# A change to a kernel

A Trainium2 kernel in raw Bass. Each change is traced through the code before it is run; then its result is given, and at the end why.

## The inputs

From the reference program:

~~~python
kernel_name = 'mk_macaron_d1_jaxref_r4_fe6fb5'
~~~

The reference program's inputs, by name, type and shape:

~~~text
L0_attn_u: float32 [2, 1024, 512]
L0_attn_W_in: float32 [2320, 512]
L0_attn_conv_w: float32 [1280, 1, 4]
L0_attn_conv_b: float32 [1280]
L0_attn_dt_bias: float32 [16]
L0_attn_A_log: float32 [16]
L0_attn_D: float32 [16]
L0_attn_norm_w: float32 [1024]
L0_attn_W_out: float32 [512, 1024]
L0_ffn_W_router: float32 [512, 8]
L0_ffn_We_gate: float32 [8, 512, 352]
L0_ffn_We_up: float32 [8, 512, 352]
L0_ffn_We_down: float32 [8, 352, 512]
L0_ffn_Ws_gate: float32 [512, 704]
L0_ffn_Ws_up: float32 [512, 704]
L0_ffn_Ws_down: float32 [704, 512]
~~~

## The kernel

This version passes the check below. Parts that the changes do not touch are left out, as marked.

~~~python
import concourse.bass as bass
from concourse import mybir
P = 128
D = 512
KD = D // P
TOK = 2048
NT = TOK // P
NB = 4
TB = NT // NB
BATCH = 2
BPB = NB // BATCH
TPB = NT // BATCH
NE = 8
FE = 352
NS = 2
# ... lines 16 to 21 left out
SJ = NS * NB // 2
# ... lines 23 to 29 left out
TILES = [(2 * BIG + t // 3, 1) if t % 3 == 2 else (2 * (t - t // 3), 2) for t in range(NTL)]
STEPS = [(j, a) for j, (_, count) in enumerate(TILES) for a in range(count)]
assert len(STEPS) == SLOTS and sorted(s + a for s, c in TILES for a in range(c)) == list(range(SLOTS))
# ... lines 33 to 43 left out
NF = len(FCH)
HEADS = 16
HD = 64
DI = HEADS * HD
KI = DI // P
NCH = 10
TAPS = 4
# ... lines 51 to 61 stand in the diff
class Chain:
    def __init__(self, eng, sem):
        self.eng, self.sem, self.count, self.turn = eng, sem, 0, 0
    def mark(self, ins):
        ins.then_inc(self.sem, 1)
        self.count += 1
    def join(self):
        self.eng.wait_ge(self.sem, self.turn + self.count)
    def step(self, ins):
        self.mark(ins)
        self.join()
    def enter(self, i, per_turn):
        self.turn, self.start, self.per_turn = i * per_turn, self.count, per_turn
    def leave(self, turns):
        assert self.count - self.start == self.per_turn, self.count - self.start
        self.count += (turns - 1) * self.per_turn
        self.turn = 0
# ... lines 79 to 84 stand in the diff
    def sb(name, shape, dt=F):
        return nc.alloc_sbuf_tensor(name, shape, dt)
    def sem(name):
        return nc.alloc_semaphore(name)
    def each(ap, n):
        return ap.rearrange("p (a o) -> p a o", o=1).broadcast_to([P, ap.shape[1], n])
    def some(ap, n):
        return ap.rearrange("p (o a) -> p o a", o=1).broadcast_to([P, n, ap.shape[1]])
    X = sb("X", [P, NT, D])
    ident = sb("ident", [P, P])
# ... lines 95 to 113 left out
    r_sum = sb("r_sum", [P, NT, NE], B16)
# ... lines 115 to 122 left out
    stri_b = sb("stri_b", [P, P], B16)
    cw = sb("cw", [P, NCH, TAPS + 1])
    hp = sb("hp", [P, 3 * HEADS])
    nw = sb("nw", [P, KI])
    negA = sb("negA", [P, HEADS])
    tri = sb("tri", [P, P])
# ... lines 129 to 135 stand in the diff
        def place(name, shape, dt=F):
            size = {F: 4, R: 4, U32: 4, B16: 2, F16: 2}[dt]
            for n in shape[1:]:
# ... lines 139 to 147 left out
    d_lo[0] = ff("d_lo0", [P, NF, D], R)
# ... lines 149 to 153 left out
    d_hi = ff("d_hi", [P, 2, NF, D], R)
    for m in range(1, RING):
        d_lo[m] = ff(f"d_lo{m}", [P, NF, D], R)
# ... lines 157 to 160 left out
    gate = ff("gate", [P, 2, D])
    hT = ff("hT", [P, 2, NF, D], R)
    xn = ff("xn", [P, NT, D])
    xs0 = ff("xs0", [P, 2, KD, D], R)
    xs1 = ff("xs1", [P, 2, KD, D], R)
    xs = [xs0, xs1]
    xn_at, xs0_at, xs1_at = (t[:].tensor.manual_sbuf_range[0] for t in (xn, xs0, xs1))
# ... lines 168 to 177 left out
    assert r_out[:].tensor.manual_sbuf_range[1] <= r_idx[:].tensor.manual_sbuf_range[0]
    assert r_in[:].tensor.manual_sbuf_range[1] <= r_cmp[:].tensor.manual_sbuf_range[0]
    oh_lo = nc.alloc_sbuf_tensor_at("oh_lo", [P, OHB, OHN, P], F16, offset=r_a[:].tensor.manual_sbuf_range[0])
    oh_hi = nc.alloc_sbuf_tensor_at("oh_hi", [P, OHB, OHN, SLOTS], F16, offset=oh_lo[:].tensor.manual_sbuf_range[1])
    assert oh_hi[:].tensor.manual_sbuf_range[1] <= 229376
    XG = 6
    xg = nc.alloc_sbuf_tensor_at("xg", [P, XG, D], F, offset=xn_at)
    yg = nc.alloc_sbuf_tensor_at("yg", [P, 2, TOPK, D], F, offset=xn_at + 8 * D * 2)
    ys = nc.alloc_sbuf_tensor_at("ys", [P, 2, 2, D], F, offset=xs0_at)
    xgT = nc.alloc_sbuf_tensor_at("xgT", [P, 2, 2, KD, P], R, offset=xs0_at + 8 * D * 2)
    mx = placer(arena)
    NQ = TB * HEADS
    zs = mx("zs", [P, TB, DI])
    wo = mx("wo", [P, 2, KI, D], R)
    xc = mx("xc", [P, NCH, D])
    y = mx("y", [P, 2, DI])
    L = mx("L", [P, HEADS, P])
    GB = mx("GB", [P, 2 * P])
    Bt = GB[:, P:2 * P]
    xdt = mx("xdt", [P, DI])
    xw = mx("xw", [P, DI])
    xD = mx("xD", [P, DI])
    dtT = xD[0:HEADS, 0:D]
    ysq = mx("ysq", [P, DI], B16)
    d_x = mx("d_x", [P, NQ])
    d_e = mx("d_e", [P, NQ])
    d_z = mx("d_z", [P, NQ])
    d_q = mx("d_q", [P, NQ])
# ... lines 206 to 212 stand in the diff
    xn_m = acc
    yT = mx("yT", [P, 2, KI, P], R)
    wdt_raw = mx("wdt_raw", [P, KD, HEADS])
    wdt = mx("wdt", [P, 2, KD, HEADS], R)
    halo = mx("halo", [P, NCH, TAPS - 1])
    ssq = mx("ssq", [P, 2])
    rs = mx("rs", [P, 2])
    aparts = mx("aparts", [P, 3, NQ], B16)
# ... lines 221 to 226 stand in the diff
    pre = mx_x("pre", [P, 2, TAPS - 1 + D])
    place_of = lambda t: t[:].tensor.manual_sbuf_range
# ... lines 229 to 235 stand in the diff
    s_x = [sem(f"s_x{b}") for b in range(NB)]
    s_const = sem("s_const")
    c_pool = sem("c_pool")
    c_dve = sem("c_dve")
# ... lines 240 to 244 left out
    s_bf = sem("s_bf")
# ... lines 246 to 307 left out
    m_raw = [sem(f"m_raw{q}") for q in range(2)]
    m_whi = sem("m_whi")
    m_wlo = sem("m_wlo")
    m_cp = sem("m_cp")
    m_pre = sem("m_pre")
# ... lines 313 to 317 left out
    m_dx = sem("m_dx")
    m_de = sem("m_de")
    m_ap = sem("m_ap")
    m_cs = sem("m_cs")
    m_ncs = sem("m_ncs")
# ... lines 323 to 329 stand in the diff
    m_Bt = sem("m_Bt")
    m_xdt = sem("m_xdt")
    m_xD = sem("m_xD")
    m_xw = sem("m_xw")
    m_C = sem("m_C")
    m_yc = sem("m_yc")
    m_yd = sem("m_yd")
    m_M = sem("m_M")
    m_D = sem("m_D")
    m_Sd = sem("m_Sd")
    m_S = sem("m_S")
    m_E = sem("m_E")
    m_yi = sem("m_yi")
    m_yg = sem("m_yg")
    m_sq = sem("m_sq")
    m_rs = sem("m_rs")
    m_F = sem("m_F")
    m_yhi = sem("m_yhi")
    m_ylo = sem("m_ylo")
    m_out = sem("m_out")
    m_res = sem("m_res")
# ... lines 351 to 361 left out
    def wait_residual(eng, k):
# ... lines 363 to 366 left out
        elif k:
            eng.wait_ge(m_res, nm * NT)
    def loop_waits(eng, i):
        def after(s, n, each_turn, unit=1):
            if n <= 0:
                return
            eng.wait_ge(s, (i * each_turn + n) * unit)
        def settle(*sems):
            for s, each_turn in sems:
                eng.wait_ge(s, i * each_turn + each_turn)
        return after, settle
    block = nc.Block()
    with block:
        @block.sync
        def _(sp):
            def load_x(b):
                sp.dma_start(X[:, b * TB:(b + 1) * TB, :], x[:, b * TB:(b + 1) * TB, :]).then_inc(s_x[b], 16)
            load_x(0)
            for dst, src in ((wr, w_router), (cw, conv), (hp, heads), (nw, norm_w)):
                sp.dma_start(dst[:], src).then_inc(s_const, 16)
            def ffn(k):
                nf, nm = phase_counts(k)
                def load_piece(piece, e, s):
                    ds = bass.ds(e, 1)
                    to, arrived = raw_at[piece][s % RING][:], f_raw[piece][s % RING]
                    if piece == 0:
                        sp.dma_start(to, w_gate[ds].rearrange("o p c n -> p (o c) n")).then_inc(arrived, 16)
                    elif piece == 1:
                        sp.dma_start(to, w_up[ds].rearrange("o p c n -> p (o c) n")).then_inc(arrived, 16)
# ... lines 396 to 400 left out
                def used(piece, s):
                    if s < NS:
                        if piece < 2:
                            sp.wait_ge(f_gu, (nf * JOBS + (s + 1) * SJ // NS) * NF)
                        else:
                            sp.wait_ge(f_dn, (nf * 2 * SJ + (s + 1) * SJ // NS) * TB)
                    else:
                        sp.wait_ge((e_g, e_u, t_dn)[piece], nf * SLOTS + LAST[s - NS] + 1)
                def load(piece, s):
# ... lines 410 to 415 left out
                    else:
                        first, count = TILES[s - NS]
                        at = first + count - 1
                        load_piece(piece, sp.value_load(slot_e[0:1, at:at + 1], min_val=0, max_val=NE - 1), s)
                for piece in range(3):
                    if k and piece < 2:
                        sp.wait_ge(m_yg, nm * NT - 2 + piece)
                    elif k:
                        wait_residual(sp, k)
# ... lines 425 to 432 left out
                for b in range(NB):
                    sp.wait_ge(n_xn, nf * NT + (b + 1) * TB)
                    sp.dma_start(token_x[b * TB * P:(b + 1) * TB * P, :].rearrange("(a p) n -> p a n", p=P),
                                 xn[:, b * TB:(b + 1) * TB]).then_inc(d_xn, 16)
                sp.wait_ge(n_slot, 2 * (nf + 1))
# ... lines 438 to 440 left out
            def mixer(k):
                nf, _ = phase_counts(k)
                sp.wait_ge(t_dn, nf * SLOTS)
                sp.wait_ge(t_tp, nf * SLOTS)
                sp.wait_ge(b_tp, nf * 2 * TB)
                sp.dma_start(zs[:], w_out.rearrange("a p k n -> p a (k n)")).then_inc(m_wo_raw, 16)
# ... lines 447 to 461 stand in the diff
            shared, routed = nf * 2 * SJ * TB, nf * TOPK * NT
            def store(first, tiles):
                sp.dma_start(out[:, first:first + tiles, :], X[:, first:first + tiles, :]).then_inc(s_out, 16)
            sp.wait_ge(f_acc, shared - SJ * TB)
            for b in range(2):
                sp.wait_ge(g_add, routed - TOPK * (NT - (b + 1) * TB))
                store(b * TB, TB)
            sp.wait_ge(g_add, routed)
            sp.wait_ge(f_acc, shared - TB)
            store((2 + SECOND[2]) * TB, TB)
            for a in range(TB):
                sp.wait_ge(f_acc, shared - TB + a + 1)
                store((2 + SECOND[3]) * TB + a, 1)
            sp.wait_ge(s_out, (3 + TB) * 16)
        @block.gpsimd
        def _(pool):
            own = Chain(pool, c_pool)
            slot_rows = lambda c: bass.IndirectOffsetOnAxis(ap=slots[:, c:c + 1], axis=0)
# ... lines 480 to 489 left out
            own.mark(pool.memset(ident[:], 0.0))
            own.mark(pool.memset(tri[:], 1.0))
# ... lines 492 to 501 left out
            def ffn(k):
# ... lines 503 to 510 left out
                for b in range(NB):
                    if b or not nm:
                        pool.wait_ge(n_var, nf * NB + b + 1 - nm)
# ... lines 514 to 526 left out
                pool.wait_ge(d_xn, (nf + 1) * NB * 16)
# ... lines 528 to 546 left out
            def mixer(k):
# ... lines 548 to 552 left out
                pool.tensor_tensor(w_hl[:, 0, 1], w_raw[:, 0], w_hl[:, 0, 0].bitcast(F), ALU.subtract).then_inc(m_wlo, 1)
                for piece in range(2):
                    pool.wait_ge(m_wo_hi, piece + 1)
                    pool.tensor_tensor(wo[:, 1, 2 * piece:2 * piece + 2], zs[:, piece].rearrange("p (k n) -> p k n", k=2),
                                       wo[:, 0, 2 * piece:2 * piece + 2].bitcast(F), ALU.subtract).then_inc(m_wo_lo0, 1)
                pool.wait_ge(g_add, nf * TOPK * NT)
                def turn(i):
                    after, settle = loop_waits(pool, i)
                    pool.tensor_tensor(S[:, 0], zero[:].broadcast_to([P, DI]), zero[:].broadcast_to([P, DI]), ALU.add)\
                        .then_inc(m_zero, 1)
                    def unit_lo(w):
                        after(m_whi, w + 1, BPB * NWU)
                        pool.tensor_tensor(w_hl[:, w % 2, 1], w_raw[:, w % 2], w_hl[:, w % 2, 0].bitcast(F),
                                           ALU.subtract).then_inc(m_wlo, 1)
                    def rms(n):
# ... lines 568 to 571 left out
                        pool.tensor_tensor(rs[:, it], rs[:, it], mhalf[:, 0:1], ALU.pow).then_inc(m_rs, 1)
                    for j in range(BPB):
# ... lines 574 to 578 left out
                        for q in range(TB):
# ... lines 580 to 592 left out
                            pool.tensor_tensor(xw[:].rearrange("p (h d) -> p h d", d=HD),
                                               xdt[:].rearrange("p (h d) -> p h d", d=HD),
                                               each(wd[:, hq], HD), ALU.mult).then_inc(m_xw, 1)
# ... lines 596 to 599 left out
                            pool.tensor_tensor(y[:, n % 2], y[:, n % 2], xD[:], ALU.add).then_inc(m_yd, 1)
                            after(m_yi, n + 1, TPB)
                            after(m_z, 8 * (j + 1), 8 * BPB)
                            pool.tensor_tensor(y[:, n % 2], y[:, n % 2], zs[:, q], ALU.mult).then_inc(m_yg, 1)
# ... lines 604 to 612 left out
        def _(act):
# ... lines 614 to 616 left out
            def split_hi(dst, src, signal):
                act.activation(dst, src, ACT.Copy).then_inc(signal, 1)
            def norm_w_out(chunks):
                act.wait_ge(m_wo_raw, 16)
                for c in chunks:
                    w = zs[:, c // 2, c % 2 * D:(c % 2 + 1) * D]
                    act.activation(w, w, ACT.Copy, scale=nw[:, c:c + 1]).then_inc(m_wo_n, 1)
# ... lines 624 to 626 left out
            def ffn(k):
# ... lines 628 to 639 left out
                def x_copy(t):
# ... lines 641 to 644 left out
                    act.activation(tmpT[t % 2][:], bank[5 + t % 3][:], ACT.Copy).then_inc(n_cp, 1)
# ... lines 646 to 672 left out
                def result(n):
                    j, a = STEPS[n]
                    first, count = TILES[j]
# ... lines 676 to 679 left out
                    act.activation(ys[:, q, a], bank[Y + n % 2][:], ACT.Copy).then_inc(t_y, 1)
# ... lines 681 to 689 left out
                for job in range(SJ):
# ... lines 691 to 702 left out
                    if job == 0:
                        act.wait_ge(n_sh, nf + 1)
                        act.activation(r_b[:], r_a[:], ACT.Exp).then_inc(n_ex, 1)
# ... lines 706 to 740 left out
            def mixer(k):
# ... lines 742 to 744 left out
                act.wait_ge(m_raw[0], 16)
# ... lines 746 to 748 left out
                def turn(i):
                    after, settle = loop_waits(act, i)
# ... lines 751 to 759 left out
                    def conv_in(n, c):
# ... lines 761 to 765 left out
                        act.activation(acc[:, c % 2], b[:], ACT.Identity, bias=cw[:, c, TAPS:TAPS + 1],
                                       scale=cw[:, c, TAPS - 1:TAPS]).then_inc(m_pre, 1)
# ... lines 768 to 770 left out
                    def y_hi(n):
                        for half in range(2):
                            after(m_F, 2 * n + half + 1, 2 * TPB)
                            after(m_out, n, TPB)
                            split_hi(yT[:, 0, 4 * half:4 * half + 4],
                                     bank[6 + half][:].rearrange("p (c t) -> p c t", c=4), m_yhi)
                    def squares(n):
                        after(m_yg, n + 1, TPB)
                        after(m_rs, n - 1, TPB)
                        after(m_sq, n, TPB)
                        act.activation(ysq[:], y[:, n % 2], ACT.Square, accum_out=ssq[:, n % 2:n % 2 + 1]).then_inc(m_sq, 1)
                    for j in range(BPB):
                        for u in range(NWU):
                            w = j * NWU + u
                            unit_hi(w + 1)
                            if u < 5:
                                for c in (2 * u, 2 * u + 1):
                                    n = j * NCH + c
                                    conv_in(n, c)
                                    if c == 1:
                                        after(m_D, j * TB, TPB)
# ... lines 792 to 796 left out
                                if u == 1:
                                    after(m_dtT, j + 1, BPB)
                                    after(m_yd, j * TB, TPB)
                                    act.activation(dtT, bank[3][0:HEADS, :], ACT.Copy).then_inc(m_dtc, 1)
# ... lines 801 to 818 stand in the diff
                        act.activation(ecs[:], cs, ACT.Exp)
                        act.activation(dec[:], tot, ACT.Exp)
                        act.activation(wd[:], d_p[:], ACT.Exp).then_inc(m_dec, 1)
# ... lines 822 to 838 stand in the diff
                                squares(n - 1)
                            act.wait_ge(l_tp, i * TPB + (n + TB + 1))
                            split_hi(xb[:, 0, :, q * P:(q + 1) * P], bank[3][:].rearrange("p (c t) -> p c t", c=KD), l_hi)
# ... lines 842 to 853 stand in the diff
        def _(dve):
            own = Chain(dve, c_dve)
# ... lines 856 to 865 left out
            def ln_scale(dst, xt, s):
                return dve.tensor_scalar(dst, xt, mv[:, s, 0:1], rstd[:, s:s + 1], ALU.subtract, ALU.mult)
            def lo_half(hl_lo, value, hl_hi, signal):
                dve.tensor_tensor(hl_lo, value, hl_hi.bitcast(F), ALU.subtract).then_inc(signal, 1)
            def ffn(k):
# ... lines 871 to 878 left out
                def block_scale(b):
                    if b or not nm:
                        dve.wait_ge(n_rstd, nf * NB + b + 1 - nm)
# ... lines 882 to 890 left out
                def shift_logits():
# ... lines 892 to 894 left out
                    dve.tensor_tensor(r_a[:], logits, each(r_1[:], NE), ALU.subtract).then_inc(n_sh, 1)
                def choose():
# ... lines 897 to 912 left out
                    dve.tensor_tensor(r_sum[:], r_msk[:, 0:NT], r_msk[:, NT:2 * NT], ALU.add).then_inc(n_msk, 1)
# ... lines 914 to 971 left out
                def one_hots(group):
                    buf = group % OHB
                    if group >= OHB:
                        dve.wait_ge(n_place_g, nf * (GROUPS - 1) + group - OHB + 1)
# ... lines 976 to 1009 left out
                def add_routed(t):
                    dve.wait_ge(g_y[t % 2], (nf * NT // 2 + t // 2 + 1) * TOPK * 16)
                    for slot in range(TOPK):
                        residual_written()
                        dve.scalar_tensor_tensor(X[:, t, :], yg[:, t % 2, slot], r_val[:, slot, t:t + 1], X[:, t, :],
                                                 ALU.mult, ALU.add).then_inc(g_add, 1)
# ... lines 1016 to 1091 left out
                for job in range(SJ):
                    v = (SJ + job) * NF + 1
                    to_mixer = job == SJ - 1 and PLAN[k + 1:k + 2] == ("mixer",)
                    for c in range(NF):
# ... lines 1096 to 1108 left out
                        first = (job * NF + c - 2) * 2
# ... lines 1110 to 1116 left out
            def mixer(k):
                nf, nm = phase_counts(k)
                wait_residual(dve, k)
                def turn(i):
                    after, settle = loop_waits(dve, i)
# ... lines 1122 to 1129 left out
                    def residual(n):
# ... lines 1131 to 1133 left out
                        dve.scalar_tensor_tensor(xt, bank[2][:], rs[:, n % 2:n % 2 + 1], xt,
                                                 ALU.mult, ALU.add).then_inc(m_res, 1)
                    for j in range(BPB):
# ... lines 1137 to 1150 left out
                        def softplus():
                            three = lambda t: t[:].rearrange("p (q h) -> p q h", h=HEADS)
                            after(m_dtp, j + 1, BPB)
                            own.step(dve.tensor_tensor(three(d_x), bank[2][:, 0:NQ].rearrange("p (q h) -> p q h", h=HEADS),
                                                       some(hp[:, 0:HEADS], TB), ALU.add))
                            own.step(dve.tensor_scalar(d_q[:], d_x[:], -1.0, None, ALU.mult))
                            dve.tensor_tensor(d_z[:], d_x[:], d_q[:], ALU.min).then_inc(m_dx, 1)
                        def log1p():
                            three = lambda t: t[:].rearrange("p (q h) -> p q h", h=HEADS)
                            after(m_de, j + 1, BPB)
                            own.step(dve.tensor_scalar(d_q[:], d_e[:], 2.0, None, ALU.add))
                            own.step(dve.reciprocal(d_p[:], d_q[:]))
                            own.step(dve.tensor_tensor(d_z[:], d_e[:], d_p[:], ALU.mult))
                            own.step(dve.tensor_tensor(d_q[:], d_z[:], d_z[:], ALU.mult))
                            own.step(dve.tensor_scalar(d_p[:], d_q[:], LOG1P[-1], None, ALU.mult))
                            for c in reversed(LOG1P[:-1]):
                                own.step(dve.scalar_tensor_tensor(d_p[:], d_p[:], c, d_q[:], ALU.add, ALU.mult))
                            own.step(dve.scalar_tensor_tensor(d_p[:], d_p[:], 1.0, d_z[:], ALU.add, ALU.mult))
                            own.step(dve.tensor_scalar(d_x[:], d_x[:], 0.0, None, ALU.max))
                            own.step(dve.scalar_tensor_tensor(dts[:], d_p[:], 2.0, d_x[:], ALU.mult, ALU.add))
                            own.step(dve.tensor_tensor(three(d_a), three(dts), some(negA[:], TB), ALU.mult))
                            own.step(dve.tensor_scalar(d_a[:], d_a[:], -1.0, DECAY_FLOOR, ALU.mult, ALU.max))
                            own.step(dve.tensor_copy(aparts[:, 0], d_a[:]))
                            own.step(dve.tensor_tensor(d_q[:], d_a[:], aparts[:, 0], ALU.subtract))
                            own.step(dve.tensor_copy(aparts[:, 1], d_q[:]))
                            own.step(dve.tensor_tensor(d_a[:], d_q[:], aparts[:, 1], ALU.subtract))
                            dve.tensor_copy(aparts[:, 2], d_a[:]).then_inc(m_ap, 1)
                        for c in range(NCH):
# ... lines 1179 to 1181 left out
                            if j and c == 3:
                                residual(j * TB - 1)
                            if c == NCH - 3:
# ... lines 1185 to 1192 stand in the diff
                            HB = HEADS // 2
                            nxt = i * TPB + (n + TB)
                            if j == BPB - 1:
# ... lines 1196 to 1207 stand in the diff
                                if half == 0:
                                    own.mark(ins)
                            ins.then_inc(m_xdt, 1)
                            if q >= 1:
                                y_lo(n - 1)
                            after(m_yd, n, TPB)
                            for half in range(2):
                                hs = slice(half * DI // 2, (half + 1) * DI // 2)
                                ins = dve.tensor_tensor(heads_of(xD[:, hs]), heads_of(bank[4 + half][:]),
                                                        each(hp[:, 2 * HEADS + half * HB:2 * HEADS + (half + 1) * HB], HD),
                                                        ALU.mult)
                                if half == 0:
                                    own.mark(ins)
                            ins.then_inc(m_xD, 1)
# ... lines 1222 to 1228 stand in the diff
                                                  some(GB[:, 0:P], GH), ALU.mult).then_inc(m_M, 1)
                            if q >= 1:
                                residual(n - 1)
                            after(m_C, n + 1, TPB)
                            after(m_dec, j + 1, BPB)
                            after(m_F, 2 * (n - 1), 2 * TPB)
                            after(m_sq, n - 1, TPB)
                            for half in range(2):
                                hs = slice(half * DI // 2, (half + 1) * DI // 2)
                                ins = dve.tensor_tensor(heads_of(y[:, n % 2, hs]), heads_of(bank[6 + half][:]),
                                                        each(ecs[:, q * HEADS + half * HB:q * HEADS + (half + 1) * HB], HD),
# ... lines 1240 to 1246 left out
                            after(m_D, n + 1, TPB)
                            after(m_Sd, n + 1, TPB)
# ... lines 1249 to 1255 stand in the diff
                            dve.tensor_tensor(y[:, n % 2, DI // 2:DI], y[:, n % 2, DI // 2:DI], bank[7][:], ALU.add)\
# ... lines 1257 to 1263 stand in the diff
                    lo_half(wo[:, 1, 2 * piece:2 * piece + 2], zs[:, piece].rearrange("p (k n) -> p k n", k=2),
                            wo[:, 0, 2 * piece:2 * piece + 2], m_wo_lo1)
                dve.wait_ge(m_wdt_hi, 1)
                lo_half(wdt[:, 1], wdt_raw[:], wdt[:, 0], m_wdt_lo)
                own_steps = 2 * TB + NCH * (TAPS - 2) + 2 + 21 + 1 + TB * 5
                with dve.Fori(0, BATCH) as i:
                    own.enter(i, BPB * own_steps + NCH * (2 * BPB - 1))
                    turn(i)
                own.leave(BATCH)
            dve.wait_ge(s_ready, READY)
# ... lines 1274 to 1281 stand in the diff
        def _(pe):
            pe.wait_ge(s_ready, READY)
            pe.wait_ge(s_bf, 1)
            pe.wait_ge(s_const, 64)
            pe.matmul(bank[0][:, 0:P], ones_b[:], tri_b[:], start=True, stop=True)
            pe.matmul(bank[0][:, P:P + NT], tri_b[:], ones_b[:, 0:NT], start=True, stop=True).then_inc(s_iota, 1)
            def ffn(k):
# ... lines 1289 to 1291 left out
                def transpose(bk, src, signal):
                    for c in range(KD):
                        ins = pe.transpose(bank[bk][:, c * P:(c + 1) * P], src[:, c * P:(c + 1) * P], ident[:])
# ... lines 1295 to 1352 left out
                def row(n, bk):
                    pe.wait_ge(t_xg[n % XG], (nf * len(range(n % XG, SLOTS, XG)) + n // XG + 1) * 16)
                    transpose(bk, xg[:, n % XG], t_tp)
                def place(part):
                    for group in GROUPS_AT[part // 2] if part % 2 else ():
                        if group == 0:
                            pe.wait_ge(f_acc, n_acc + PLACE_JOB * TB)
                        pe.wait_ge(n_oh, nf * GROUPS + group + 1)
# ... lines 1361 to 1363 left out
                        ins.then_inc(n_place if group == GROUPS - 1 else n_place_g, 1)
# ... lines 1365 to 1490 left out
            def mixer(k):
                def turn(i):
                    after, settle = loop_waits(pe, i)
                    def y_features(n):
                        after(m_yg, n + 1, TPB)
                        for half in range(2):
                            for c in range(4):
                                ins = pe.transpose(bank[6 + half][:, c * P:(c + 1) * P],
                                                   y[:, n % 2, (4 * half + c) * P:(4 * half + c + 1) * P], ident[:])
                            ins.then_inc(m_F, 1)
                    def project(n):
# ... lines 1502 to 1505 left out
                        after(m_res, n, TPB)
                        m = 0
                        for half in range(2):
                            after(m_ylo, 2 * n + half + 1, 2 * TPB)
                            for c in range(4 * half, 4 * half + 4):
                                for hy, hw in HALVES:
                                    ins = pe.matmul(bank[2][:], yT[:, hy, c], wo[:, hw, c],
# ... lines 1513 to 1518 stand in the diff
                            w = j * NWU + u
                            after(m_wlo, w + 1, BPB * NWU)
                            wt = w_hl[:, w % 2]
                            if u < 5:
# ... lines 1523 to 1529 stand in the diff
                                    m = 0
                                    for kc in range(KD):
# ... lines 1532 to 1540 left out
                                if u == 1:
                                    pe.wait_ge(m_wdt_lo, 1)
                                    for m, (kc, (hw, hx)) in enumerate([(c, h) for c in range(KD) for h in HALVES]):
                                        ins = pe.matmul(bank[3][0:HEADS, :], wdt[:, hw, kc], xb[:, hx, kc],
                                                        start=(m == 0), stop=(m == 3 * KD - 1))
                                    ins.then_inc(m_dtT, 1)
                                if u == 2:
                                    after(m_dtc, j + 1, BPB)
                                    after(m_res, j * TB, TPB)
                                    for q in range(TB):
                                        ins = pe.matmul(bank[2][:, q * HEADS:(q + 1) * HEADS], dtT[:, q * P:(q + 1) * P],
# ... lines 1552 to 1557 stand in the diff
                                        wait_residual(pe, k)
                                        after(m_ylo, 2 * j * TB, 2 * TPB)
                                        after(m_yi, j * TB, TPB)
                                    else:
                                        after(m_z, n - 1, 8 * BPB)
                                    for q in (2 * half, 2 * half + 1):
                                        m = 0
                                        for kc in range(KD):
                                            for hx, hw in HALVES:
                                                ins = pe.matmul(bank[6 + half][:, (q % 2) * WU:(q % 2 + 1) * WU],
                                                                xb[:, hx, kc, q * P:(q + 1) * P], wt[:, hw, kc],
# ... lines 1569 to 1600 stand in the diff
                            after(m_dtc, j + 1, BPB)
                            pe.wait_ge(l_lo, i * TPB + (n + TB))
                            pe.matmul(bank[3][:, 0:P], xc[:, 0, tt], xc[:, 1, tt], start=True, stop=True)
                            pe.transpose(bank[3][:, P:2 * P], xc[:, 0, tt], ident[:]).then_inc(m_G, 1)
                            after(m_S, n, TPB)
                            for half in range(2):
                                for c in range(4):
# ... lines 1608 to 1618 stand in the diff
                            after(m_ylo, 2 * n, 2 * TPB)
                            if q == 0:
                                after(m_z, 8 * (j + 1), 8 * BPB)
                            for half in range(2):
                                ins = pe.matmul(bank[6 + half][:], xc[:, 1, tt], S[:, n % 2, half * 512:(half + 1) * 512],
                                                start=True, stop=True)
# ... lines 1625 to 1630 stand in the diff
                            ins.then_inc(l_tp, 1)
                            after(m_xw, n + 1, TPB)
                            after(m_xD, n + 1, TPB)
                            for half in range(2):
                                ins = pe.matmul(bank[4 + half][:], Bt, xw[:, half * 512:(half + 1) * 512],
                                                start=True, stop=True)
                            ins.then_inc(m_D, 1)
                            after(m_yc, n + 1, TPB)
                            for g in range(HG):
                                after(m_M, HG * n + g + 1, HG * TPB)
# ... lines 1641 to 1650 stand in the diff
            for k, what in enumerate(PLAN):
                (ffn if what == "ffn" else mixer)(k)
def arrange(inputs):
# ... lines 1654 to 1658 left out
    def experts(routed, shared):
        half = shared.shape[1] // NS
        return np.concatenate([routed, shared.reshape(D, NS, half).transpose(1, 0, 2)])
    x = a["L0_attn_u"].reshape(NT, P, D).transpose(1, 0, 2)
    w_in = a["L0_attn_W_in"].T
    units = np.concatenate([w_in[:, 2 * DI:2 * DI + 2 * P], w_in[:, DI:2 * DI], w_in[:, :DI]], axis=1)
    units = by_rows(units.reshape(D, NWU, WU).transpose(1, 0, 2))
    taps = np.concatenate([a["L0_attn_conv_w"].reshape(-1, TAPS), a["L0_attn_conv_b"][:, None]], axis=1)
    taps = np.concatenate([taps[DI:], taps[:DI]]).reshape(NCH, P, TAPS + 1).transpose(1, 0, 2)
    heads = np.concatenate([a["L0_attn_dt_bias"], a["L0_attn_A_log"], a["L0_attn_D"]])
    w_out = by_rows(a["L0_attn_W_out"].T)
    return {
# ... lines 1671 to 1674 left out
        "w_down": np.concatenate([a["L0_ffn_We_down"], a["L0_ffn_Ws_down"].reshape(NS, FE, D)]),
        "w_in": units,
        "w_dt": by_rows(w_in[:, 2 * DI + 2 * P:]),
        "conv": taps,
        "heads": np.broadcast_to(heads, (P, heads.size)),
# ... lines 1680 to 1696 left out
~~~

## The check

Each version is built for the chip and then run in the instruction-level simulator with its race detector on. The run must end, and the outputs must be finite and agree with the reference within bounds. A version can fail by a data race, a semaphore race, a deadlock, NaN or inf, wrong values, a read of memory that it has not written, or a refusal by the build. The simulator fills memory that was never written with NaN and refuses most reads of bytes that still belong to an earlier tile.

## Change 1, to the kernel above

~~~diff
--- before.py
+++ after.py
@@ -51,11 +51,11 @@
 WU = 256
 NWU = 9
 HG = 4
+CS_UNIT = 7
 GH = HEADS // HG
 EPS = 1e-5
 ROUTE = 0.5
 DECAY_FLOOR = -120.0
-MASKED = -30000.0
 HALVES = [(0, 0), (0, 1), (1, 0)]
 LOG1P = [1.0 / (2 * k + 1) for k in range(1, 9)]
 PLAN = ("ffn", "mixer", "ffn")
@@ -79,6 +79,7 @@
 def program(nc, x, w_router, w_gate, w_up, w_down, w_in, w_dt, conv, heads, norm_w, w_out, out):
     token_x = nc.dram_tensor("token_x", (TOK, D), mybir.dt.float32, kind="Internal").ap()
     routed_y = nc.dram_tensor("routed_y", (SLOTS * P, D), mybir.dt.float32, kind="Internal").ap()
+    cs_rows = nc.dram_tensor("cs_rows", (TB * HEADS, P), mybir.dt.float32, kind="Internal").ap()
     F, R, B16, U32 = mybir.dt.float32, mybir.dt.float32r, mybir.dt.bfloat16, mybir.dt.uint32
     F16 = mybir.dt.float16
     ACT, ALU, AX = mybir.ActivationFunctionType, mybir.AluOpType, mybir.AxisListType
@@ -129,7 +130,6 @@
     tri_b = sb("tri_b", [P, P], B16)
     ones_b = sb("ones_b", [P, P], B16)
     ident_b = sb("ident_b", [P, P], B16)
-    mask_b = sb("mask_b", [P, P], B16)
     arena = nc.sbuf_base
     def placer(start):
         at = [(start + 63) // 64 * 64]
@@ -206,7 +206,7 @@
     d_p = mx("d_p", [P, NQ])
     dts = mx("dts", [P, NQ])
     d_a = mx("d_a", [P, NQ])
-    ncs = mx("ncs", [P, NQ])
+    cs_k = mx("cs_k", [P, NQ])
     w_raw = mx("w_raw", [P, 2, KD, WU])
     S = mx("S", [P, 2, DI])
     acc = mx("acc", [P, 2, D])
@@ -221,6 +221,7 @@
     ecs = mx("ecs", [P, NQ])
     dec = mx("dec", [P, NQ])
     wd = mx("wd", [P, NQ])
+    csT = mx("csT", [P, P])
     xb = xs0
     mx_x = placer(xs1_at)
     w_hl = mx_x("w_hl", [P, 2, 2, KD, WU], R)
@@ -229,7 +230,7 @@
     assert place_of(zs)[1] <= place_of(d_lo[0])[1] and place_of(wo)[1] <= place_of(u_hi)[1]
     assert place_of(w_raw)[0] == place_of(xg)[0] and place_of(w_raw)[1] <= place_of(yg)[0]
     assert place_of(acc)[0] >= place_of(yg)[1] and place_of(xgT)[1] <= xs1_at
-    assert place_of(wdt_raw)[0] >= xn_at + 3 * TB * D * 4 and place_of(wd)[1] <= xs0_at
+    assert place_of(wdt_raw)[0] >= xn_at + 3 * TB * D * 4 and place_of(csT)[1] <= xs0_at
     assert place_of(g_lo[0])[1] <= place_of(zs)[0] + 2 * DI * 4 and place_of(u_lo[0])[1] <= place_of(zs)[0] + 3 * DI * 4
     assert place_of(w_hl) == place_of(xs1)
     bank = [nc.alloc_psum_tensor(f"bank{i}", [P, 512], F) for i in range(8)]
@@ -323,7 +324,10 @@
     m_dec = sem("m_dec")
     m_zp = sem("m_zp")
     m_z = sem("m_z")
-    m_B = sem("m_B")
+    m_csT = sem("m_csT")
+    m_rows = sem("m_rows")
+    m_Lraw = [sem(f"m_Lraw{g}") for g in range(HG)]
+    m_Gm = sem("m_Gm")
     m_L = sem("m_L")
     m_G = sem("m_G")
     m_xt = sem("m_xt")
@@ -447,15 +451,28 @@
                 for j in range(2):
                     sp.dma_start(w_raw[:, j], w_in[j]).then_inc(m_raw[j], 16)
                 sp.dma_start(wdt_raw[:], w_dt).then_inc(m_wdt, 16)
-                with sp.Fori(0, BPB * NWU - 1) as i:
-                    for q in range(2):
-                        w = i * 2 + 2 + q
-                        sp.wait_ge(m_wlo, w - 1)
-                        u = sp.snap(w % NWU)
-                        sp.dma_start(w_raw[:, q], w_in[bass.ds(u, 1), :, :, :].rearrange("o p c n -> p (o c) n"))\
-                            .then_inc(m_raw[q], 16)
-                sp.wait_ge(m_wlo, BATCH * BPB * NWU - 1)
-                sp.dma_start(w_raw[:, 0], w_in[0]).then_inc(m_raw[0], 16)
+                def unit(w):
+                    sp.wait_ge(m_wlo, w - 1)
+                    sp.dma_start(w_raw[:, w % 2], w_in[w % NWU]).then_inc(m_raw[w % 2], 16)
+                def decay_rows(n):
+                    for g in range(HG):
+                        if n:
+                            sp.wait_ge(m_E, HG * (n - 1) + g + 1)
+                        first = n % TB * HEADS + g * GH
+                        row = cs_rows[first:first + GH, :].rearrange("(o r) n -> o (r n)", o=1)
+                        sp.dma_start(L[:, g * GH:(g + 1) * GH].rearrange("p h t -> p (h t)"),
+                                     row.broadcast_to([P, GH * P])).then_inc(m_Lraw[g], 16)
+                for b in range(NB):
+                    for u in range(NWU):
+                        if u == NWU - 1:
+                            sp.wait_ge(m_csT, b + 1)
+                            sp.dma_start(cs_rows, csT[0:NQ, :]).then_inc(m_rows, 16)
+                        w = b * NWU + u + 2
+                        if w <= NB * NWU:
+                            unit(w)
+                    sp.wait_ge(m_rows, (b + 1) * 16)
+                    for q in range(TB):
+                        decay_rows(b * TB + q)
             for k, what in enumerate(PLAN):
                 (ffn if what == "ffn" else mixer)(k)
             nf, _ = phase_counts(len(PLAN))
@@ -801,18 +818,21 @@
                             else:
                                 if u == 5:
                                     conv_out(j * NCH + NCH - 1, NCH - 1)
+                                    after(m_dx, j + 1, BPB)
+                                    act.activation(d_e[:], d_z[:], ACT.Exp).then_inc(m_de, 1)
                                     act.wait_ge(m_wo_lo0, 2)
                                     act.wait_ge(m_wo_lo1, 2)
                                     after(m_yg, j * TB, TPB)
+                                if u == CS_UNIT:
+                                    after(m_cs, j + 1, BPB)
+                                    after(m_ncs, j + 1, BPB)
+                                    act.activation(csT[0:NQ, :], bank[2][0:NQ, 3 * NQ:3 * NQ + P], ACT.Copy).then_inc(m_csT, 1)
                                 for half in range(2):
                                     n = j * 8 + (u - 5) * 2 + half
                                     after(m_zp, n + 1, 8 * BPB)
                                     act.activation(zs[:, 2 * half:2 * half + 2, (u - 5) * WU:(u - 4) * WU],
                                                    bank[6 + half][:].rearrange("p (q n) -> p q n", q=2),
                                                    ACT.Silu).then_inc(m_z, 1)
-                                if u == 6:
-                                    after(m_dx, j + 1, BPB)
-                                    act.activation(d_e[:], d_z[:], ACT.Exp).then_inc(m_de, 1)
                         after(m_cs, j + 1, BPB)
                         after(m_ncs, j + 1, BPB)
                         cs, tot = bank[2][:, NQ:2 * NQ], bank[2][:, 2 * NQ:3 * NQ]
@@ -822,17 +842,17 @@
                         for q in range(TB):
                             n = j * TB + q
                             for g in range(HG):
-                                after(m_B, HG * n + g + 1, HG * TPB)
-                                after(m_E, n, TPB)
+                                after(m_Lraw[g], n + 1, TPB, unit=16)
                                 for h in range(g * GH, (g + 1) * GH):
-                                    ins = act.activation(L[:, h], bank[g % 2][:, (h % GH) * P:(h % GH + 1) * P], ACT.Exp,
-                                                         bias=ncs[:, q * HEADS + h:q * HEADS + h + 1])
-                                ins.then_inc(m_L, 1)
+                                    ins = act.activation(L[:, h], L[:, h], ACT.Relu, scale=-1.0,
+                                                         bias=cs_k[:, q * HEADS + h:q * HEADS + h + 1])
+                                own.step(ins)
+                                group = L[:, g * GH:(g + 1) * GH]
+                                act.activation(group, group, ACT.Exp, scale=-1.0).then_inc(m_L, 1)
                                 if g == 0:
-                                    after(m_G, n + 1, TPB)
+                                    after(m_Gm, n + 1, TPB)
                                     after(m_D, n, TPB)
-                                    after(m_M, HG * n, HG * TPB)
-                                    act.activation(GB[:], bank[3][:, 0:2 * P], ACT.Copy).then_inc(m_Bt, 1)
+                                    act.activation(Bt, bank[3][:, P:2 * P], ACT.Copy).then_inc(m_Bt, 1)
                                 if g == 1 and q >= 1:
                                     y_hi(n - 1)
                             if q >= 1:
@@ -842,12 +862,14 @@
                     y_hi(TPB - 1)
                     squares(TPB - 1)
                     settle((m_zp, 8 * BPB), (m_conv, BPB * NCH), (m_xc, BPB * NCH),
-                           (m_yg, TPB), (m_D, TPB), (m_E, TPB), (m_M, HG * TPB), (m_rs, TPB), (m_sq, TPB),
+                           (m_yg, TPB), (m_D, TPB), (m_E, HG * TPB), (m_M, HG * TPB), (m_rs, TPB), (m_sq, TPB),
                            (m_out, TPB), (m_yd, TPB))
                 act.wait_ge(m_wdt, 16)
                 split_hi(wdt[:, 0], wdt_raw[:], m_wdt_hi)
                 with act.Fori(0, BATCH) as i:
+                    own.enter(i, TPB * HG)
                     turn(i)
+                own.leave(BATCH)
             for k, what in enumerate(PLAN):
                 (ffn if what == "ffn" else mixer)(k)
         @block.vector
@@ -1185,8 +1207,8 @@
                                 softplus()
                         log1p()
                         after(m_cs, j + 1, BPB)
-                        own.step(dve.tensor_scalar(ncs[:], bank[2][:, NQ:2 * NQ], -1.0, None, ALU.mult))
-                        dve.tensor_tensor(d_p[:], bank[2][:, 2 * NQ:3 * NQ], ncs[:], ALU.add).then_inc(m_ncs, 1)
+                        own.step(dve.tensor_copy(cs_k[:], bank[2][:, NQ:2 * NQ]))
+                        dve.tensor_tensor(d_p[:], bank[2][:, 2 * NQ:3 * NQ], cs_k[:], ALU.subtract).then_inc(m_ncs, 1)
                         for q in range(TB):
                             n = j * TB + q
                             hq = slice(q * HEADS, (q + 1) * HEADS)
@@ -1196,12 +1218,14 @@
                                 nxt = dve.snap(nxt % NT)
                             x_next = X[:, bass.ds(nxt, 1), :].rearrange("p o n -> p (o n)")
                             ln_stats([x_next], [q], l_var)
+                            after(m_G, n + 1, TPB)
+                            dve.tensor_tensor(GB[:, 0:P], bank[3][:, 0:P], tri[:], ALU.mult).then_inc(m_Gm, 1)
                             for half in range(2):
                                 hs = slice(half * DI // 2, (half + 1) * DI // 2)
                                 after(m_xt, 2 * n + half + 1, 2 * TPB)
                                 if half == 0:
                                     after(m_xw, n, TPB)
-                                    after(m_E, n, TPB)
+                                    after(m_E, HG * n, HG * TPB)
                                 ins = dve.tensor_tensor(heads_of(xdt[:, hs]), heads_of(bank[4 + half][:]),
                                                         each(dts[:, q * HEADS + half * HB:q * HEADS + (half + 1) * HB], HD),
                                                         ALU.mult)
@@ -1222,7 +1246,7 @@
                             dve.wait_ge(l_rstd, i * TPB + (n + TB + 1))
                             dve.wait_ge(l_tp, i * TPB + (n + TB - 1))
                             ln_scale(xn_m[:, q % 2], x_next, q).then_inc(l_xn, 1)
-                            after(m_Bt, n + 1, TPB)
+                            after(m_Gm, n + 1, TPB)
                             for g in range(HG):
                                 after(m_L, HG * n + g + 1, HG * TPB)
                                 dve.tensor_tensor(L[:, g * GH:(g + 1) * GH], L[:, g * GH:(g + 1) * GH],
@@ -1249,7 +1273,7 @@
                             new = S[:, (n + 1) % 2]
                             own.mark(dve.tensor_tensor(new[:, 0:DI // 2], new[:, 0:DI // 2], bank[4][:], ALU.add))
                             dve.tensor_tensor(new[:, DI // 2:DI], new[:, DI // 2:DI], bank[5][:], ALU.add).then_inc(m_S, 1)
-                            after(m_E, n + 1, TPB)
+                            after(m_E, HG * (n + 1), HG * TPB)
                             after(m_yd, n + 1, TPB)
                             own.mark(dve.tensor_tensor(y[:, n % 2, 0:DI // 2], y[:, n % 2, 0:DI // 2], bank[6][:],
                                                        ALU.add))
@@ -1257,7 +1281,7 @@
                                 .then_inc(m_yi, 1)
                     y_lo(TPB - 1)
                     residual(TPB - 1)
-                    settle((m_xw, TPB), (m_yd, TPB), (m_E, TPB), (m_F, 2 * TPB), (m_sq, TPB), (m_out, TPB),
+                    settle((m_xw, TPB), (m_yd, TPB), (m_E, HG * TPB), (m_F, 2 * TPB), (m_sq, TPB), (m_out, TPB),
                            (m_yg, TPB), (l_tp, TPB))
                 for piece in range(2, 4):
                     dve.wait_ge(m_wo_hi, piece + 1)
@@ -1274,8 +1298,7 @@
             own.mark(dve.tensor_copy(tri_b[:], tri[:]))
             own.mark(dve.tensor_copy(ident_b[:], ident[:]))
             own.mark(dve.memset(ones_b[:], 1.0))
-            own.mark(dve.tensor_tensor(stri_b[:], tri[:], ident[:], ALU.subtract))
-            dve.tensor_scalar(mask_b[:], tri[:], 1.0, -MASKED, ALU.subtract, ALU.mult).then_inc(s_bf, 1)
+            dve.tensor_tensor(stri_b[:], tri[:], ident[:], ALU.subtract).then_inc(s_bf, 1)
             for k, what in enumerate(PLAN):
                 (ffn if what == "ffn" else mixer)(k)
         @block.tensor
@@ -1513,6 +1536,16 @@
                                                     start=(m == 0), stop=(m == 3 * KI - 1))
                                     m += 1
                         ins.then_inc(m_out, 1)
+                    def decays(j):
+                        after(m_ap, j + 1, BPB)
+                        for dst, mat in ((1, tri_b), (2, ones_b)):
+                            for p in range(3):
+                                pe.matmul(bank[2][:, dst * NQ:(dst + 1) * NQ], mat[:], aparts[:, p],
+                                          start=(p == 0), stop=(p == 2))
+                        for p in range(3):
+                            ins = pe.matmul(bank[2][0:NQ, 3 * NQ:3 * NQ + P], aparts[:, p], tri_b[:],
+                                            start=(p == 0), stop=(p == 2))
+                        ins.then_inc(m_cs, 1)
                     for j in range(BPB):
                         pe.wait_ge(l_lo, i * TPB + (j + 1) * TB)
                         for u in range(NWU):
@@ -1523,7 +1556,6 @@
                                 for c in (2 * u, 2 * u + 1):
                                     n = j * NCH + c
                                     if c < 2:
-                                        after(m_L, HG * j * TB, HG * TPB)
                                         after(m_pre, j * NCH, BPB * NCH)
                                     else:
                                         after(m_pre, n - 1, BPB * NCH)
@@ -1552,6 +1584,8 @@
                                                         ident[0:HEADS, 0:HEADS], start=True, stop=True)
                                     ins.then_inc(m_dtp, 1)
                             else:
+                                if u == CS_UNIT:
+                                    decays(j)
                                 for half in range(2):
                                     n = j * 8 + (u - 5) * 2 + half
                                     if u == 5:
@@ -1569,32 +1603,9 @@
                                                                 start=(m == 0), stop=(m == 3 * KD - 1))
                                                 m += 1
                                     ins.then_inc(m_zp, 1)
-                        after(m_ap, j + 1, BPB)
-                        for dst, mat in ((1, tri_b), (2, ones_b)):
-                            for p in range(3):
-                                ins = pe.matmul(bank[2][:, dst * NQ:(dst + 1) * NQ], mat[:], aparts[:, p],
-                                                start=(p == 0), stop=(p == 2))
-                        ins.then_inc(m_cs, 1)
-                        def decays(n, q, g):
-                            if q == 0 and g < 2:
-                                after(m_pre, (j + 1) * NCH, BPB * NCH)
-                            else:
-                                after(m_L, HG * n + g - 1, HG * TPB)
-                            dst = bank[g % 2]
-                            pe.matmul(dst[:].rearrange("p (h t) -> p h t", h=GH), ident_b[:], some(mask_b[:], GH),
-                                      start=True, stop=False)
-                            for h in range(GH):
-                                col = q * HEADS + g * GH + h
-                                for p in range(3):
-                                    ins = pe.matmul(dst[:, h * P:(h + 1) * P],
-                                                    aparts[:, p, col:col + 1].broadcast_to([P, P]), tri_b[:],
-                                                    start=False, stop=(h == GH - 1 and p == 2))
-                            ins.then_inc(m_B, 1)
                         for q in range(TB):
                             n = j * TB + q
                             tt = slice(q * P, (q + 1) * P)
-                            decays(n, q, 0)
-                            decays(n, q, 1)
                             if q == 0:
                                 after(m_xc, (j + 1) * NCH, BPB * NCH)
                             after(m_Bt, n, TPB)
@@ -1608,11 +1619,8 @@
                                     ins = pe.transpose(bank[4 + half][:, c * P:(c + 1) * P],
                                                        xc[:, 2 + 4 * half + c, tt], ident[:])
                                 ins.then_inc(m_xt, 1)
-                            decays(n, q, 2)
                             if q >= 1:
                                 y_features(n - 1)
-                            decays(n, q, 3)
-                            if q >= 1:
                                 project(n - 1)
                             pe.wait_ge(m_zero, i + 1)
                             after(m_yi, n, TPB)
@@ -1625,6 +1633,7 @@
                             ins.then_inc(m_C, 1)
                             pe.wait_ge(l_xn, i * TPB + (n + TB + 1))
                             after(m_Bt, n + 1, TPB)
+                            after(m_Gm, n + 1, TPB)
                             for c in range(KD):
                                 ins = pe.transpose(bank[3][:, c * P:(c + 1) * P], xn_m[:, q % 2, c * P:(c + 1) * P],
                                                    ident[:])
@@ -1641,10 +1650,10 @@
                                 for h in range(g * GH, (g + 1) * GH):
                                     ins = pe.matmul(bank[6 + h // 8][:, (h % 8) * HD:(h % 8 + 1) * HD], L[:, h],
                                                     xdt[:, h * HD:(h + 1) * HD], start=True, stop=True)
-                            ins.then_inc(m_E, 1)
+                                ins.then_inc(m_E, 1)
                     y_features(TPB - 1)
                     project(TPB - 1)
-                    settle((m_S, TPB), (m_L, HG * TPB), (m_pre, BPB * NCH), (m_res, TPB), (m_ylo, 2 * TPB),
+                    settle((m_S, TPB), (m_pre, BPB * NCH), (m_res, TPB), (m_ylo, 2 * TPB),
                            (m_yi, TPB), (m_Bt, TPB), (m_z, 8 * BPB), (m_dec, BPB), (l_lo, TPB))
                 with pe.Fori(0, BATCH) as i:
                     turn(i)
~~~

### Trace

1. Hunks in order.
 - Constants: `CS_UNIT = 7` added, `MASKED` dropped.
 - DRAM `cs_rows` (64, 128) added; `mask_b` removed; `ncs` becomes `cs_k`; `csT` [P, P] added with its assert.
 - Semaphores: `m_B` out; `m_csT`, `m_rows`, four `m_Lraw`, `m_Gm` in.
 - SP: the unit loads are unrolled; `csT` goes to `cs_rows`; `decay_rows` fills L.
 - ACT: `d_e` Exp moves to u = 5; `csT` copy at u = 7; L by Relu then Exp; only Bt is copied; settle and `own` changed.
 - DVE: `cs_k`; `GB[:, 0:P]` masked by `tri`; `m_E` in units of HG; `s_bf` moves.
 - PE: `decays(j)` at u = 7 into bank 2; the decay matmuls in banks 0 and 1 go; `m_E` per group.

2. Space. From `w_raw`, which an assert pins to `xn_at`: w_raw 8192, S 8192, acc 4096, yT 8192 make 28672. wdt_raw 256, wdt 512, halo 128, ssq 64, rs 64, aparts 384, and ecs, dec, wd 768 make 30848. csT adds 512: 31360. xs0 starts at xn_at + 16·512·4 = 32768, so the new assert holds by 1408 bytes. wdt_raw starts at 28672, above 24576. Dropping `mask_b` lowers both arenas by the same 256 bytes.

3. Is the arithmetic the same? `aparts[:, p]` as stationary and `tri_b` as moving give csT[col, t] = sum over k ≤ t of a[k, col], the three parts summed. Row first = n%4·16 + 4g matches heads 4g to 4g+3, and L[s, h, t] holds cs_t. Relu with scale −1 and bias `cs_k` is relu(cs_s − cs_t). `d_a` is negated and floored, so cs falls with t, and for t ≥ s exp(−relu) is exp(cs_t − cs_s). For t < s it is 1, and `GB` times `tri` is 0 there. Nothing overflows. `d_p` is tot − cs, as before.

4. Bank 2. The columns are dt 0:64, cs 64:128, tot 128:192 and the new 192:320, below 512. Each group of three finishes before the next start. The Trainium skill says a start clears written bits over the bank, not data, so finished columns survive. Does a reader collide with PE at u = 7? `after(m_ap, j + 1)` follows DVE's softplus read. The earlier residual reads are covered by `after(m_res, j * TB)` at u = 2. ACT's csT copy waits `m_ncs`, which follows both DVE reads, so ACT and DVE are apart. `project`'s opening waits are left out; the added csT read precedes ACT's ecs and dec reads in program order, whose end `m_dec` marks, so it asks for no later release than those reads do.

5. Does moving decays to u = 7 make a cycle? PE needs `m_ap`; DVE's log1p needs `m_de`; ACT gives it at u = 5 after `m_dx`, which DVE issued at c = 7 from PE's u = 2 result. ACT at u = 7 needs `m_cs` and `m_ncs`, neither waiting for a later ACT instruction. The chain ends.

6. SP order. Block 0: u = 0..7 loads units 2..9, each on `m_wlo >= w - 1`. At u = 8 SP waits `m_csT >= 1`; ACT needs only unit 8 by then, already loaded, and unit 9 for `unit_hi` at u = 8. Then unit 10 waits for the lo of unit 8, which PE needs before the q loop anyway. decay_rows(3) waits `m_E` up to 12, the n = 2 groups; block 1's units 11 onward follow. Last block: u = 7 gives w = 36, wait 35, unit 0 to slot 0; u = 8 gives 37 and is skipped. This matches the old final load.

7. L as a buffer. DMA n, group g waits `m_E >= 4(n-1)+g+1`: the PE matmuls that read the group have finished, and they followed M, which followed Exp. For n = 15, g = 3 it is 60. ACT waits (i·8+n+1)·16 on its own group's semaphore with one DMA in flight, so the full 16 means landed. At n = 0 there is no `m_E` wait, but `m_csT` descends from PE's `m_cs` and DVE's `m_ap`, and DVE began the mixer with `wait_residual`; earlier tenants of those bytes are done.

8. `cs_rows` and `csT`. Write to read: `m_rows >= 16(b+1)`. Could the block 1 write meet block 0 row reads still in flight? ACT waited on `m_Lraw` for all four n before it made the next csT, and SP waits for that `m_csT`. The same chain covers the csT overwrite against the earlier DMA read, since row reads followed `m_rows`.

9. ACT's Relu to Exp. A same-engine read after write needs a wait; `own.step(ins)` waits on the fourth Relu, and the strict FIFO covers the first three. Steps per turn are 8·4 = 32, equal to `TPB * HG`. ACT's definition of `own` is in left-out lines; no printed line contradicts it. `cs_k` is rewritten only after the next `m_de`, behind all Relu reads.

10. GB and bank 3. DVE reads bank 3 after `m_G`; ACT waits `m_Gm` before reading the Bt half, so the two do not overlap. PE waits `m_Bt` and `m_Gm` before its xn transposes. DVE's M waits `m_Gm`, closing its own read after write. Bt's only reader is PE, covered by `after(m_D, n)`. Could DVE's early `m_G` wait hang? PE's G(n) needs `m_Bt` n and `l_lo` n+TB, both from step n−1. ACT's g = 0 waits Gm, issued before DVE's `y_lo`, which needs `y_hi` after g = 1. No cycle.

11. `m_E` now counts 4 per n: DVE uses 4n for xdt, 4(n+1) for y, and both printed settles use HG·TPB. PE's dropped `m_L` waits guarded banks 0 and 1 against the removed decays; conv keeps `m_pre`, at 10 for j = 1, and it is settled per turn. `s_bf` sits on the last of the DVE's in-order setup writes, and nothing printed reads `mask_b` any more.

12. Every suspicion closes. The riskiest access is the DRAM round trip into L; `sp.wait_ge(m_E, HG * (n - 1) + g + 1)` and ACT's `m_Lraw` wait close it on the side of L, and step 8's waits on `m_rows` and `m_csT` on the side of `cs_rows`. Left-out lines (`project`'s waits, ACT's `own`) leave a small remainder. The forecast is a pass.

Verdict before the run: it passes the check (chance of passing: 84 in 100).

### Result

The version passed the check. It also gave the right result on a Trainium2 chip.

## Why change 1 passed

A near version failed with a data race:

~~~text
PsumBankConflict: PSUM bank conflict (core 0): Activation READ(bank2) and the earlier DVE READ(bank2) both use PSUM bank 2, partitions 0-31, and nothing orders them: the earlier instruction is DVE instruction #612 and engine Activation is only synchronized with DVE instructions through #611.
Prior Instruction I-7532 : DVE TensorScalarPtr wait:S[m_cs]>=R[DVE_tmp_7399] out=[dt.float32@ncs_108_set:[[64, 128], [1, 64]]] in=[dt.float32@bank2_set+64:[[512, 128], [1, 64]], -1] op0=AluOpType.mult reverse0=False op1=AluOpType.bypass reverse1=False apply_transpose=False is_tensor_scalar_addr=False is_scalar_tensor_tensor=False is_tensor_tensor_scan=False negate_second_output=False  update:S[c_dve]++1
[cut]
~~~

From that version to this one (the hunks that bear on the fault; 4 others are left out):

~~~diff
--- before.py
+++ after.py
@@ -826,4 +826,5 @@
                                 if u == CS_UNIT:
                                     after(m_cs, j + 1, BPB)
+                                    after(m_ncs, j + 1, BPB)
                                     act.activation(csT[0:NQ, :], bank[2][0:NQ, 3 * NQ:3 * NQ + P], ACT.Copy).then_inc(m_csT, 1)
                                 for half in range(2):
@@ -1203,6 +1208,6 @@
                         log1p()
                         after(m_cs, j + 1, BPB)
-                        own.step(dve.tensor_scalar(ncs[:], bank[2][:, NQ:2 * NQ], -1.0, None, ALU.mult))
-                        dve.tensor_tensor(d_p[:], bank[2][:, 2 * NQ:3 * NQ], ncs[:], ALU.add).then_inc(m_ncs, 1)
+                        own.step(dve.tensor_copy(cs_k[:], bank[2][:, NQ:2 * NQ]))
+                        dve.tensor_tensor(d_p[:], bank[2][:, 2 * NQ:3 * NQ], cs_k[:], ALU.subtract).then_inc(m_ncs, 1)
                         for q in range(TB):
                             n = j * TB + q
~~~

The easiest place to break is bank 2 at `u == CS_UNIT`. PE's `decays(j)` raises `m_cs` once. That one signal releases DVE, which reads `bank[2][:, NQ:2 * NQ]` and then `bank[2][:, 2 * NQ:3 * NQ]`, and also ACT, which reads `bank[2][0:NQ, 3 * NQ:3 * NQ + P]` for `csT`. The columns differ, but the bank and partitions 0-63 are shared. By the Trainium skill's PSUM page, ScalarE and VectorE may not access one bank × quadrant together, reads included, so `m_cs` alone is not enough.

The line that keeps it right is `after(m_ncs, j + 1, BPB)` before the `csT` copy. `m_ncs` sits on DVE's second bank 2 read, and `own.step` has already waited for the first.

The near version lacked that line. Its message names DVE #612, the `ncs` read of `bank2_set+64` that waits on `m_cs`, against an Activation read of bank 2 ordered only through #611. The Activation instruction is not printed; it is likely the `csT` copy, and #611 likely the `aparts` copy that raises `m_ap`. In the passing version `tensor_copy(cs_k[:], ...)` makes the same kind of read, so the changed DVE operation does not protect it; the added wait does.

The trace in hindsight. The forecast was right. Step 4 decided it: "ACT's csT copy waits `m_ncs`, which follows both DVE reads, so ACT and DVE are apart", the very wait the near version lacked. Recounted, the placement ends at 31360 of 32768 bytes, the last slot 0 load waits for 35, and the last L load waits for 60. Step 9 rested on ACT's `own`, whose definition is left out, and step 4 partly on the left-out opening waits of `project`. The simulator pass and the right result on the chip show that neither broke in those runs.

To carry over. When a change adds a ScalarE read of a PSUM bank × quadrant that VectorE also reads after the same matmul signal, check for a wait that orders one read after the other's completion (here ScalarE's wait on VectorE's), even where both only read and their columns are disjoint.
